# A change to a kernel

A Trainium2 kernel in raw Bass. Each change is traced through the code before it is run; then its result is given, and at the end why.

## The inputs

From the reference program:

~~~python
kernel_name = 'mk_gps_d1_gnn_r32_90b7ad'
~~~

The reference program's inputs, by name, type and shape:

~~~text
x: float32 [3125, 256]
src: int32 [50000]
dst: int32 [50000]
L0_gnn_W1: float32 [256, 512]
L0_gnn_b1: float32 [512]
L0_gnn_g1: float32 [512]
L0_gnn_bt1: float32 [512]
L0_gnn_W2: float32 [512, 256]
L0_gnn_b2: float32 [256]
L0_gnn_g2: float32 [256]
L0_gnn_bt2: float32 [256]
L0_gnn_eps_gin: float32 []
L0_mix_Wq: float32 [4, 256, 256]
L0_mix_Wk: float32 [4, 256, 256]
L0_mix_Wv: float32 [4, 256, 256]
L0_mix_Wo: float32 [4, 256, 256]
L0_mix_bo: float32 [4, 256]
L0_mix_ln1_g: float32 [4, 256]
L0_mix_ln1_b: float32 [4, 256]
L0_mix_W1: float32 [4, 256, 1024]
L0_mix_b1: float32 [4, 1024]
L0_mix_W2: float32 [4, 1024, 256]
L0_mix_b2: float32 [4, 256]
L0_mix_ln2_g: float32 [4, 256]
L0_mix_ln2_b: float32 [4, 256]
L0_ffn_router_w: float32 [8, 256]
L0_ffn_w1: float32 [8, 256, 256]
L0_ffn_b1: float32 [8, 256]
L0_ffn_w2: float32 [8, 256, 256]
L0_ffn_b2: float32 [8, 256]
~~~

## The kernel

This version passes the check below. Parts that the changes do not touch are left out, as marked.

~~~python
from contextlib import ExitStack
import concourse.bass as bass
from concourse import mybir
F32 = mybir.dt.float32
F16 = mybir.dt.float16
I32 = mybir.dt.int32
U32 = mybir.dt.uint32
ALU = mybir.AluOpType
ACT = mybir.ActivationFunctionType
AX = mybir.AxisListType.X
ds = bass.ds
N, D, L, E = 3125, 256, 4, 8
P = 128
TT = 125
TG = 5
GT = TT * TG
NG = N // GT
NT = N // TT
KC = D // P
FF = 4 * D
FC = FF // P
HEADS, DH = 8, 32
SCALE = DH ** -0.25
EPS = 1e-5
EDGES = 50000
ER = EDGES // TT
# ... lines 27 to 33 stand in the diff
GF = 2 * D
GC = GF // P
W_UP = 64.0
K_UP = 256.0
C_DOWN = 1.0 / (W_UP * K_UP)
PARTS = ((0, 375), (375, 250))
PAIRS = ((0, 250), (250, 250), (500, 125))
PASSES = ((0, 0), (0, 1), (1, 0))
QV0, K0, WO0, WA = 0, KC * 2 * D, KC * 3 * D, 2050
W10, W20, WB = 0, KC * FF, 4100
WAS, WBS = WA // NG, WB // NG
NPRM = 6 * KC + FC
MWC = 8195
MWS = MWC // NG
def build(nc, a):
    ctx = ExitStack()
    with ctx:
        def sb(name, shape, dt):
            return ctx.enter_context(nc.sbuf_tensor(name, shape, dt))
        def sem(name):
            return ctx.enter_context(nc.semaphore(name))
        X = sb("X", [TT, NT * D], F32)
        Z = sb("Z", [TT, (NT + 1) * D], F32)
        ft32 = sb("FT", [P, KC * N], F32)[:, :]
        FT = ft32.bitcast(F16).rearrange("p (s c n) -> p s c n", s=2, c=KC)
        KV = sb("KV", [P, 12800], F32)
        WAs = sb("WAs", [P, 2, WA], F16)
        wb32 = sb("WBs", [P, WB], F32)[:, :]
        hid32 = sb("HID", [P, FC * GT], F32)[:, :]
        WBs = wb32.bitcast(F16).rearrange("p (s n) -> p s n", s=2)
        HID = hid32.bitcast(F16).rearrange("p (s c n) -> p s c n", s=2, c=FC)
        H1 = sb("H1", [TT, TG, D], F32)
        QS = sb("QS", [TT, TG, D], F32)
        H2 = QS
        QN = sb("QN", [TT, TG, D], F32)
        STA = sb("STA", [P, WAS], F32)
        STB = sb("STB", [P, WBS], F32)
        BIAS = sb("BIAS", [2 * L, 2 * D], F16)
        SEL = sb("SEL", [2 * L, L, TT], F16)
        PRM = sb("PRM", [P, NPRM], F32)
        PR0 = sb("PR0", [P, 2 * KC], F32)
        IDF = sb("IDF", [P, P], F32)
        MASK = sb("MASK", [P, P], F32)
        EPSB = sb("EPSB", [TT, 2], F32)
        EXPO = sb("EXPO", [P, 8], F32)
        QMX = sb("QMX", [TT, TG, HEADS], F32)
        QSUM = sb("QSUM", [TT, TG, HEADS], F32)
        RINV = sb("RINV", [TT, TG, HEADS], F32)
        KMX = sb("KMX", [P, KC, 3], F32)
        KM = sb("KM", [P, KC], F32)
        NKB = sb("NKB", [P, KC], F32)
        KDIF = sb("KDIF", [P, KC], F32)
        FAC = sb("FAC", [P, KC], F32)
        KSG = sb("KSG", [P, KC, 3], F32)
        KS = sb("KS", [P, KC], F32)
        RKS = sb("RKS", [P, KC], F32)
        CTXA = hid32[:, 3500:3500 + KC * P].rearrange("p (c n) -> p c n", c=KC)
        CTXM = hid32[:, 3200:3200 + KC * P].rearrange("p (c n) -> p c n", c=KC)
        CTX = hid32[:, 4000:4000 + KC * P].bitcast(F16).rearrange("p (s c n) -> p s c n", s=2, c=KC)
        M = sb("M", [P, 2, KC, D], F16)
        V0 = 11400
        V = KV[:TT, V0:V0 + TG * D].bitcast(F16).rearrange("p (s n) -> p s n", s=2)
        KE = hid32[:, 0:KC * GT].rearrange("p (c n) -> p c n", c=KC)
        KT = hid32[:TT, KC * GT:KC * GT + 2 * TG * P].bitcast(F16).rearrange(
            "p (s m j c) -> p s m j c", s=2, m=KC, j=TG)
        XIN = QS
        DSTI, DSTF = KV[:TT, 0:ER].bitcast(I32), KV[:TT, ER:2 * ER]
        EDGI = hid32[:, 2750:2750 + NT + 1].bitcast(I32)
        EDGF = sb("EDGF", [P, NT + 1], F32)[:, :]
        JUNK = KV[:TT, 2 * ER:2 * ER + NT * ER // 2].bitcast(F16).rearrange("p (t n) -> p t n", t=NT)
        XNH = KV[:TT, 12800 - N // TT * D:12800].bitcast(F16)
        ONES = hid32[:, 2800:2800 + P]
        CNT = sb("CNT", [TT, NT + 1], F32)
        SEG = sb("SEG", [P, NT + 1], F32)
        SEGI = sb("SEGI", [P, NT + 1], I32)
        GRI = sb("GRI", [P, NT], I32)
        GRF = hid32[:, 2400:2400 + 5 * (NT + 1)].rearrange("p (k t) -> p k t", k=5)
        KIDI = sb("KIDI", [P, 2], I32)
# ... lines 112 to 157 left out
        class Unit:
            def __init__(self, k):
# ... lines 160 to 164 left out
                self.stats = sem(f"ln{k}_stats")
# ... lines 166 to 168 left out
                self.turned = sem(f"ln{k}_turned")
                self.hi = sem(f"ln{k}_hi")
                self.lo = sem(f"ln{k}_lo")
        UX, U1, U2, U3 = Unit("x"), Unit("1"), Unit("2"), Unit("3")
        names = """edge_consts dst_float list_step bn_step x_loaded xn_hl_hi xn_hl_lo xn_stored z_init ctx_scl fac ctx_turned k_sum consts consts0 prm0_loaded prm_loaded wa_loaded wa_used wa_split wb_loaded wb_used wb_split k_mm k_max v_hi q_max qv_mm qv_evac q_exp q_sum q_rinv q_norm q_turned q_hi q_lo ke ke_turned kt_hi kt_lo ctx_zero ctx_mm ctx_acc ctx_lo m_mm m_hi m_lo ao_mm ao_evac f1_mm g_hi g_lo f2_mm f2_evac eps_ready out_stored held dst_loaded cnt cnt_mm g_list list_ready consts1 bias_step oh_loc oh_done agg_mm agg_add gw_loaded zs z_turned zt t_mm t_evac t_stat bn_mv bn_b xhl_loaded xhl_used th_relu th_hi th_lo y_mm y_evac y_stat r_relu r_turned x1 x_in_loaded x_in_used x_plus mw_loaded mw_used mw_split rw_lo x_tok log_mm log rt comb cbg cb_turned ct cb_mm cb_add e1_mm eg_hi eg_lo e2_mm e_out""".split()
        S = {n: sem(n) for n in names}
# ... lines 175 to 177 left out
        def by_twos(engine, body):
            with engine.Fori(0, NG // 2) as i:
# ... lines 180 to 182 left out
        def hold(engine, semaphore, value):
            engine.wait_ge(semaphore, value)
            engine.sem_inc(S["held"], 1)
# ... lines 186 to 190 left out
        def _(sp):
            sp.dma_start(X[:, 0:TG * D].rearrange("p (j d) -> p j d", j=TG),
                         a["x"][0:GT, :].rearrange("(j p) d -> p j d", j=TG)).then_inc(S["x_loaded"], 16)
# ... lines 194 to 197 left out
            def load_x(g):
                sp.dma_start(X[:, ds(g * (TG * D), TG * D)].rearrange("p (j d) -> p j d", j=TG),
                             a["x"].rearrange("(g j p) d -> g p j d", g=NG, j=TG)[ds(g, 1)]
                             .rearrange("a p j d -> p (a j) d")).then_inc(S["x_loaded"], 16)
# ... lines 202 to 212 left out
            with sp.Fori(0, NG - 1) as g:
                sp.wait_ge(S["x_loaded"], 16 * g + 16)
                load_x(g + 1)
            with sp.Fori(0, NG - 1) as g:
# ... lines 217 to 228 left out
            with sp.Fori(0, L) as l:
                sp.wait_ge(U1.lo, 15 * l + 13)
# ... lines 231 to 238 left out
                with sp.Fori(1, NG) as g:
# ... lines 240 to 244 left out
                with sp.Fori(0, NG - 1) as g:
# ... lines 246 to 255 left out
            with sp.Fori(0, NG) as g:
# ... lines 257 to 267 left out
            with sp.Fori(0, NG) as g:
                sp.wait_ge(S["mw_used"], g + 1)
                sp.dma_start(STM, a["mw"][:, ds(g, 1), :].rearrange("p a c -> p (a c)")).then_inc(S["mw_loaded"], 16)
            with sp.Fori(0, NG) as g:
# ... lines 272 to 277 left out
        def _(pool):
# ... lines 279 to 282 left out
            def rstd(U, u):
                hold(pool, U.moments, (u + 1) * TG)
# ... lines 285 to 306 left out
            rstd(UX, 0)
# ... lines 308 to 312 left out
            hold(pool, S["consts1"], 1)
# ... lines 314 to 324 left out
            def split_a(i, g):
                hold(pool, S["wa_split"], 3 * i + 1)
# ... lines 327 to 330 left out
                hold(pool, S["wa_split"], 3 * i + 3)
                pool.sem_inc(S["wa_used"], 1)
            def split_b(i, g):
                hold(pool, S["wb_split"], 3 * i + 1)
# ... lines 335 to 338 left out
                hold(pool, S["wb_split"], 3 * i + 3)
                pool.sem_inc(S["wb_used"], 1)
            with pool.Fori(0, NG - 1) as g:
                rstd(UX, g + 1)
                rstd(U1, g)
                split_a(g, g)
            rstd(U1, NG - 1)
            split_a(NG - 1, NG - 1)
            def gathers(n, slots):
                for r in slots:
                    pool.wait_ge(idx_loaded[r], 16 * n + 16)
                    hold(pool, S["agg_mm"], n * RING + r + 1)
# ... lines 351 to 355 left out
            hold(pool, S["xn_stored"], 16 * NG)
            gathers(0, range(EXTRA))
            with pool.Fori(0, L) as l:
# ... lines 359 to 369 left out
                with pool.Fori(1, NG) as g:
# ... lines 371 to 373 left out
                gathers(l * NG, range(4, RING))
                with pool.Fori(0, NG - 1) as g:
                    n = l * NG + g
                    gathers(n + 1, range(0, 4))
                    rstd(U2, n + 1)
                    gathers(n + 1, range(4, RING))
                    rstd(U1, n + NG)
                    split_a(n + NG, g)
                split_a(l * NG + 2 * NG - 1, NG - 1)
                gathers(l * NG + NG, range(EXTRA))
                rstd(U1, l * NG + 2 * NG - 1)
            def bn_scales(i, chunks, g0, b0):
                pool.wait_ge(S["bn_mv"], (GC, GC + KC)[i])
                pool.tensor_scalar(BVE[:, 0, :chunks], BMV[:, :chunks, 1], 1.0, EPS, ALU.mult, ALU.add).then_inc(S["bn_step"], 1)
                pool.wait_ge(S["bn_step"], 4 * i + 1)
                pool.tensor_tensor(BVE[:, 1, :chunks], BVE[:, 0, :chunks], EXPO[:, :chunks], ALU.pow).then_inc(S["bn_step"], 1)
                pool.wait_ge(S["bn_step"], 4 * i + 2)
                pool.tensor_tensor(BVE[:, 2, :chunks], BVE[:, 1, :chunks], GPR[:, g0:g0 + chunks], ALU.mult).then_inc(S["bn_step"], 1)
                pool.wait_ge(S["bn_step"], 4 * i + 3)
                pool.tensor_tensor(BVE[:, 0, :chunks], BVE[:, 2, :chunks], BMV[:, :chunks, 0], ALU.mult).then_inc(S["bn_step"], 1)
                pool.wait_ge(S["bn_step"], 4 * i + 4)
                pool.tensor_tensor(BVE[:, 3, :chunks], GPR[:, b0:b0 + chunks], BVE[:, 0, :chunks], ALU.subtract).then_inc(S["bn_b"], 1)
            pool.wait_ge(S["gw_loaded"], 80)
            pool.tensor_scalar(RWF[:, 1, :], RWF[:, 0, :], W_UP, 0.0, ALU.mult, ALU.add).then_inc(S["rw_lo"], 1)
            pool.wait_ge(S["rw_lo"], 1)
            pool.tensor_copy(RW[:, 0, :], RWF[:, 1, :]).then_inc(S["rw_lo"], 1)
            pool.wait_ge(S["rw_lo"], 2)
            pool.tensor_tensor(RW[:, 1, :], RWF[:, 1, :], RW[:, 0, :], ALU.subtract).then_inc(S["rw_lo"], 1)
            hold(pool, U1.h, (L + 1) * NT)
            pool.sem_inc(S["x_in_used"], 1)
            with pool.Fori(0, NG) as g:
                xg = X[:, ds(g * TG * D, TG * D)].rearrange("p (j d) -> p j d", j=TG)
                pool.wait_ge(S["x_in_loaded"], 16 * g + 16)
                pool.tensor_tensor(xg, xg, XIN[:, :, :], ALU.add).then_inc(S["x_plus"], 1)
                hold(pool, S["x_plus"], g + 1)
                pool.sem_inc(S["x_in_used"], 1)
            bn_scales(0, GC, GC, 2 * GC)
            bn_scales(1, KC, 3 * GC + KC, 3 * GC + 2 * KC)
            def add_tokens(g):
                xg = X[:, ds(g * TG * D, TG * D)].rearrange("p (j d) -> p j d", j=TG)
                pool.wait_ge(U3.h, (g + 1) * TG)
                pool.tensor_tensor(xg, xg, H1[:, :, :], ALU.add).then_inc(S["x_tok"], 1)
            rstd(U3, 0)
            with pool.Fori(1, NG) as g:
                add_tokens(g - 1)
                rstd(U3, g)
            add_tokens(NG - 1)
        @block.tensor
        def _(pe):
            pe.sem_inc(S["q_turned"], 1)
            pe.sem_inc(S["ke_turned"], 2)
            pe.sem_inc(S["ctx_mm"], 2)
            for c in ("y_mm", "cb_mm"):
                pe.sem_inc(S[c], 1)
            pe.sem_inc(S["r_turned"], 1)
            pe.sem_inc(S["z_turned"], 1)
            pe.sem_inc(S["agg_mm"], RING)
            for U in (U1, U2, U3):
                pe.sem_inc(U.turned, 1)
            def turn(U, u, H, free, pairs=(0, 1, 2)):
                for i in pairs:
                    off, w = PAIRS[i]
                    pe.wait_ge(U.h, u * TG + (2 * i + 2 if i < 2 else TG))
                    if i in free:
                        pe.wait_ge(*free[i])
                    for t in range(w // TT):
                        for c in range(KC):
                            last = pe.transpose(PT[:, i % 2, c * 250 + t * TT:c * 250 + (t + 1) * TT],
                                                H[:, 2 * i + t, c * P:(c + 1) * P], IDF[:TT, :TT])
                    last.then_inc(U.turned, 1)
            def mm3(out, lhs, rhs, chunks, more=False):
                for k in range(chunks):
                    for s, (x, y) in enumerate(PASSES):
                        last = pe.matmul(out, lhs(x, k), rhs(y, k), start=(k == 0 and s == 0),
                                         stop=(not more and k == chunks - 1 and s == len(PASSES) - 1))
                return last
            pe.wait_ge(S["consts"], 10)
            turn(U1, 0, H1, {2: (U1.lo, 2)})
            pe.wait_ge(S["cnt"], NT - 1)
            pe.matmul(TM[:, 0, 0:NT + 1], ONES[:TT], CNT[:, :], start=True, stop=True).then_inc(S["cnt_mm"], 1)
            turn(U1, 1, H1, {0: (U1.lo, 4), 2: (U1.lo, 5)})
            pe.wait_ge(S["g_list"], 6)
            pe.matmul(TM[:, 1, :], ONES, DIAG.rearrange("p w h n -> p (w h n)"), start=True, stop=True).then_inc(S["cnt_mm"], 1)
            pe.wait_ge(S["list_ready"], 3)
            with pe.Fori(2, NG - 1) as g:
                turn(U1, g, H1, {0: (U1.lo, g * 3 + 1), 2: (U1.lo, g * 3 + 2)})
            def bias(out, l, w):
                return pe.matmul(out, SEL[:, ds(l, 1), :].rearrange("p a c -> p (a c)"), BIAS[:, w * D:(w + 1) * D],
                                 start=False, stop=True)
            def k_product(l, g, n):
                pe.wait_ge(U1.lo, 3 * n + 4)
                pe.wait_ge(S["kt_lo"], KC * n + KC)
                for m in range(KC):
                    for p, (off, w) in enumerate(PARTS):
                        mm3(FFP[:, 2 * m + p, :w],
                            lambda x, k: WAs[:, x, K0 + k * D + m * P:K0 + k * D + (m + 1) * P],
                            lambda y, k: ft(y, k, g * GT + off, w), KC).then_inc(S["k_mm"], 1)
            def qv_product(l, g, n, tiles=range(TG)):
                for j in tiles:
                    if j != 1:
                        pe.wait_ge(S["qv_evac"], n * TG + 1 + (j - 1 if j else 0))
                    mm3(TM[:TT, j % 2, :], lambda x, k: ft(x, k, g * GT + j * TT, TT),
                        lambda y, k: WAs[:, y, QV0 + k * 2 * D:QV0 + (k + 1) * 2 * D], KC).then_inc(S["qv_mm"], 1)
            def turn_q(n, pairs=(0, 1, 2)):
                for i in pairs:
                    off, w = PAIRS[i]
                    pe.wait_ge(S["q_norm"], n * TG + (2 * i + 2 if i < 2 else TG) + 1)
                    if i != 1:
                        pe.wait_ge(S["q_lo"], n * 3 + 1 + (1 if i else 0))
                    for t in range(w // TT):
                        for c in range(KC):
                            last = pe.transpose(PT[:, i % 2, c * 250 + t * TT:c * 250 + (t + 1) * TT],
                                                QN[:, 2 * i + t, c * P:(c + 1) * P], IDF[:TT, :TT])
                    last.then_inc(S["q_turned"], 1)
            def attention_out(l, g, n, first, second):
                for j in range(TG):
                    if j == 0:
                        pe.wait_ge(*first)
                        pe.wait_ge(S["q_lo"], 3 * n + 4)
                    if j == 1:
                        pe.wait_ge(*second)
                    if j > 1:
                        pe.wait_ge(S["ao_evac"], n * TG + j)
                    mm3(TM[:TT, j % 2, :D], lambda x, k: ft(x, k, g * GT + j * TT, TT),
                        lambda y, k: M[:, y, k, :], KC, more=True)
                    bias(TM[:TT, j % 2, :D], l, 0).then_inc(S["ao_mm"], 1)
            def aggregate(n, u, free):
                pe.wait_ge(S["oh_done"], n * RING + u + 1)
                pe.wait_ge(*free)
                pe.wait_ge(gathered[u], 16 * EC * n + 16 * EC)
                for c in range(EC):
                    for s in range(2):
                        last = pe.matmul(TM[:TT, u % 2, :D], OH[:, u, c, :], GAT[:, u, c, s * D:(s + 1) * D],
                                         start=(c == 0 and s == 0), stop=(c == EC - 1 and s == 1))
                last.then_inc(S["agg_mm"], 1)
            def ff1(l, g, n, free):
                pe.wait_ge(U2.lo, 3 * n + 4)
                for m in range(FC):
                    if m >= 2:
                        pe.wait_ge(S["g_lo"], 16 * n + 2 * m - 2 + 1)
                    for p, (off, w) in enumerate(PARTS):
                        mm3(FFP[:, 2 * (m % 2) + p, :w],
                            lambda x, k: WBs[:, x, W10 + k * FF + m * P:W10 + k * FF + (m + 1) * P],
                            lambda y, k: ft(y, k, g * GT + off, w), KC).then_inc(S["f1_mm"], 1)
                    u = m - 1
                    if 0 <= u < RING:
                        aggregate(n, u, free if u < 2 else (S["agg_add"], n * RING + u))
            def ff2(l, n, j, free=None):
                if free is not None:
                    pe.wait_ge(*free)
                if j == 0:
                    pe.wait_ge(S["g_lo"], 16 * n + 17)
                elif j > 1:
                    pe.wait_ge(S["f2_evac"], n * TG + j)
                mm3(TM[:TT, j % 2, :D], lambda x, k: HID[:, x, k, j * TT:(j + 1) * TT],
                    lambda y, k: WBs[:, y, W20 + k * D:W20 + (k + 1) * D], FC, more=True)
                bias(TM[:TT, j % 2, :D], l, 1).then_inc(S["f2_mm"], 1)
            def step(l, g, n, free, before, after):
                ff1(l, g, n, free)
                banks = [(S["agg_add"], (n + 1) * RING), (S["agg_add"], (n + 1) * RING + 1)]
                if before:
                    turn(U1, n + NG - 1, H1, {0: (U2.lo, 3 * n + 4), 2: (U1.lo, 3 * (n + NG - 1) + 2)}, (0, 1))
                if after:
                    attention_out(l, g + 1, n + 1, *banks)
                    banks = [(S["ao_evac"], (n + 2) * TG + 1), None]
                if before:
                    turn(U1, n + NG - 1, H1, {2: (U1.lo, 3 * (n + NG - 1) + 2)}, (2,))
# ... lines 541 to 543 left out
                if after:
                    turn(U2, n + 1, H2, {0: (U1.lo, 3 * (n + NG) + 1), 2: (U2.lo, 3 * (n + 1) + 2)}, (0, 1))
                ff2(l, n, 3)
                if after:
                    turn(U2, n + 1, H2, {0: (U1.lo, 3 * (n + NG) + 1), 2: (U2.lo, 3 * (n + 1) + 2)}, (2,))
                ff2(l, n, 4)
            with pe.Fori(0, L) as l:
# ... lines 551 to 557 left out
                def context(n):
                    pe.wait_ge(U1.lo, 3 * (l * NG + NG) + 1)
# ... lines 560 to 572 left out
                turn(U1, u4, H1, {0: (U2.lo, 3 * l * NG + 1)}, (0, 1))
                turn_k(l * NG, 0)
                qv_product(l, 0, l * NG, (2,))
                turn(U1, u4, H1, {2: (U1.lo, 3 * u4 + 2)}, (2,))
                turn_k(l * NG, 1)
                qv_product(l, 0, l * NG, (3, 4))
                with pe.Fori(1, NG) as g:
# ... lines 580 to 606 left out
                turn(U2, n0, H2, {0: (U1.lo, 3 * (n0 + NG) + 1), 2: (U2.lo, 3 * n0 + 2)})
                step(l, 0, n0, (S["ao_evac"], (n0 + 1) * TG + 1), False, True)
                with pe.Fori(1, NG - 1) as g:
# ... lines 610 to 614 left out
            def turn_z(g):
                for i, (off, w) in enumerate(PAIRS):
                    pe.wait_ge(S["zs"], g + 1)
                    pe.wait_ge(S["zt"], 3 * g + 1 + (1 if i == 2 else 0))
                    for t in range(w // TT):
                        for c in range(KC):
                            last = pe.transpose(PT[:, i % 2, c * 250 + t * TT:c * 250 + (t + 1) * TT],
                                                H1[:, 2 * i + t, c * P:(c + 1) * P], IDF[:TT, :TT])
# ... lines 623 to 669 left out
            def logits(g):
                pe.wait_ge(U3.lo, 3 * g + 4)
# ... lines 672 to 680 left out
            for g in range(NG):
                free = {0: (U3.lo, 3 * g + 1), 2: (U3.lo, 3 * g + 2)}
                turn(U3, g, H1, free, (0, 1))
                if g + 2 < NG:
                    turn_r(g + 2, g % 2)
                turn(U3, g, H1, free, (2,))
# ... lines 687 to 725 left out
            def expert_group(g, last):
# ... lines 727 to 734 left out
                with pe.Fori(1, E // 2 - 1) as h:
# ... lines 736 to 746 left out
            with pe.Fori(0, NG - 1) as g:
# ... lines 748 to 750 left out
        def _(act):
# ... lines 752 to 756 left out
            def ln_hi(U, u, g, scale, bias, pairs=(0, 1, 2)):
                for i in pairs:
                    off, w = PAIRS[i]
                    act.wait_ge(U.turned, 3 * u + i + 2)
# ... lines 761 to 769 left out
            def rows_of_xn(g):
                for j in range(TG):
                    act.wait_ge(UX.h, g * TG + j + 1)
# ... lines 773 to 783 left out
            count_edges(range(1, NA))
            rows_of_xn(1)
            split_hi_a(1, 1)
            ln_hi(U1, 0, 0, PR0[:, 0:KC], PR0[:, KC:2 * KC])
            count_edges(range(NA, NT))
            with act.Fori(2, NG) as g:
                rows_of_xn(g)
                split_hi_a(g, g)
                ln_hi(U1, g - 1, g - 1, PR0[:, 0:KC], PR0[:, KC:2 * KC])
# ... lines 793 to 799 left out
            def phase_a(l, g, n, with_q):
# ... lines 801 to 822 left out
                def early(pairs):
                    if with_q:
                        q_hi(g - 1, n - 1, pairs)
                    else:
                        ln_hi(U1, n + NG - 1, NG - 1, PRM[:, 16:18], PRM[:, 18:20], pairs)
# ... lines 828 to 846 left out
                hold(act, S["f2_evac"], l * NG * TG + 1)
# ... lines 848 to 857 left out
            hold(act, S["xn_stored"], 16 * NG)
            with act.Fori(0, L) as l:
                n0 = l * NG
                phase_a(l, 0, n0, False)
                with act.Fori(1, NG) as g:
# ... lines 863 to 865 left out
                hold(act, S["m_mm"], l + 1)
# ... lines 867 to 873 left out
                with act.Fori(1, NG - 1) as g:
                    n = l * NG + g
                    gelu(n)
                    ln_hi(U1, n + NG - 1, g - 1, PRM[:, 0:2], PRM[:, 2:4])
# ... lines 878 to 880 left out
                ln_hi(U1, n0 + 2 * NG - 2, NG - 2, PRM[:, 0:2], PRM[:, 2:4])
# ... lines 882 to 907 left out
            def gnn2(g, u, last):
                if not last:
                    relu_hi(g + 1, 1 - u)
                for m in range(KC):
                    for p, (off, w) in enumerate(PARTS):
                        hold(act, S["y_mm"], 4 * g + 2 * m + p + 2)
# ... lines 914 to 917 left out
            hold(act, S["bn_b"], 1)
# ... lines 919 to 921 left out
            hold(act, S["th_lo"], NG * GC)
# ... lines 923 to 926 left out
            def mw_hi(g):
                hold(act, S["mw_loaded"], 16 * g + 16)
                act.activation(MW[:, 0, ds(g * MWS, MWS)], STM, ACT.Copy, scale=W_UP).then_inc(S["mw_split"], 1)
            def tokens_hi(g):
                for i, (off, w) in enumerate(PAIRS):
                    act.wait_ge(U3.turned, 3 * g + i + 2)
                    act.activation(FT[:, 0, :, ds(g * GT + off, w)],
                                   PT[:, i % 2, 0:500].rearrange("p (c w) -> p c w", c=KC)[:, :, :w],
                                   ACT.Copy).then_inc(U3.hi, 1)
            relu_out(0, 0)
            relu_out(1, 1)
            mw_hi(0)
            hold(act, S["r_turned"], TG + 1)
            relu_out(2, 0)
            for g in range(NG):
                tokens_hi(g)
                if g + 3 < NG:
                    hold(act, S["r_turned"], (g + 2) * TG + 1)
                    relu_out(g + 3, (g + 1) % 2)
                if g + 1 < NG:
                    mw_hi(g + 1)
            act.wait_ge(S["rt"], 2)
            act.activation(RT[:, 1, :, :], RT[:, 0, :, :], ACT.Exp).then_inc(S["rt"], 1)
            def combine_up(g):
                act.wait_ge(S["cb_turned"], g + 1)
                act.wait_ge(S["cb_mm"], g * TG + 1)
                act.activation(CT[:, 0:4 * TT], PT[:E, 0, 0:4 * TT], ACT.Copy).then_inc(S["ct"], 1)
                act.activation(CT[:, 4 * TT:GT], PT[:E, 1, 0:TT], ACT.Copy).then_inc(S["ct"], 1)
            def expert_gelu(g, e, q):
                x = g * E + e
                for m in range(KC):
                    for p, (off, w) in enumerate(PARTS):
                        ps = FFP[:, 2 * m + p, :w]
                        hold(act, S["e1_mm"], 4 * x + 2 * m + p + 1)
                        act.activation(HID[:, 0, 2 * q + m, off:off + w], ps, ACT.Gelu,
                                       bias=EB1[:, ds(e * KC + m, 1)], scale=1 / W_UP).then_inc(S["eg_hi"], 1)
                        act.activation(ps, ps, ACT.Gelu, bias=EB1[:, ds(e * KC + m, 1)],
                                       scale=1 / W_UP).then_inc(S["eg_hi"], 1)
            def expert_group(g, last):
                with act.Fori(0, E // 2 - 1) as h:
                    expert_gelu(g, h * 2 + 1, 1)
                    expert_gelu(g, h * 2 + 2, 0)
                if not last:
                    combine_up(g + 1)
                expert_gelu(g, E - 1, 1)
                if not last:
                    expert_gelu(g + 1, 0, 0)
            expert_gelu(0, 0, 0)
            combine_up(0)
            with act.Fori(0, NG - 1) as g:
                expert_group(g, False)
            expert_group(NG - 1, True)
        @block.vector
        def _(v):
            for s, c in (("qv_evac", 1), ("q_lo", 1), ("kt_lo", 2), ("ctx_acc", 2), ("ao_evac", 1),
                         ("f2_evac", 1), ("g_lo", 1)):
                v.sem_inc(S[s], c)
            v.sem_inc(U1.lo, 1)
            v.sem_inc(U2.lo, 1)
            v.sem_inc(U3.lo, 1)
            v.sem_inc(S["oh_loc"], RING)
            v.sem_inc(S["agg_add"], 1)
            v.sem_inc(S["k_sum"], 1)
            for c in ("x1", "log", "cb_add", "e_out", "mw_used"):
                v.sem_inc(S[c], 1)
            v.sem_inc(S["eg_lo"], 4)
            def stats(U, u, src):
                for j in range(TG):
                    v.bn_stats(U.ST[:, j, :], src(j)).then_inc(U.stats, 1)
                hold(v, U.stats, u * TG + TG)
                for j in range(TG):
                    v.bn_aggr(U.MV[:, j, :], U.ST[:, j, :]).then_inc(U.moments, 1)
            def norm(U, u, src, dst):
                v.wait_ge(U.scales, 3 * u + 3)
                for j in range(TG):
                    v.tensor_scalar(dst(j), src(j), U.RS[:, j:j + 1], U.MR[:, j:j + 1], ALU.mult,
                                    ALU.subtract).then_inc(U.h, 1)
            def ln_lo(U, u, g, pairs=(0, 1, 2)):
                for i in pairs:
                    off, w = PAIRS[i]
                    v.wait_ge(U.hi, 12 * u + 4 * (i + 1))
                    v.tensor_tensor(FT[:, 1, :, ds(g * GT + off, w)],
# ... lines 1009 to 1022 stand in the diff
                    v.wait_ge(S["xn_hl_hi"], g * TG + j + 1)
# ... lines 1024 to 1038 stand in the diff
            v.tensor_copy(SEG[:, :], SEGI[:, :]).then_inc(S["list_step"], 1)
            v.wait_ge(S["list_step"], 2)
            v.tensor_tensor(GRF[:, 0, 0:NT], SEG[:, 1:NT + 1], SEG[:, 0:NT], ALU.subtract).then_inc(S["list_step"], 1)
            v.wait_ge(S["list_step"], 3)
            v.tensor_scalar(GRI[:, :], GRF[:, 0, 0:NT], 1 / EG, (EG - 1) / (2 * EG), ALU.mult, ALU.add).then_inc(S["list_step"], 1)
            v.wait_ge(S["list_step"], 4)
            v.tensor_copy(GRF[:, 1, 0:NT], GRI[:, :]).then_inc(S["list_step"], 1)
            v.memset(GRF[:, 4, :], 1.0).then_inc(S["list_step"], 1)
            v.memset(GRF[:, 3, 0:1], 0.0).then_inc(S["list_step"], 1)
            v.wait_ge(S["list_step"], 7)
            v.tensor_tensor_scan(GRF[:, 2, 0:NT], GRF[:, 4, 0:NT], GRF[:, 1, 0:NT], 0.0, ALU.mult, ALU.add)\
                .then_inc(S["list_step"], 1)
            v.wait_ge(S["list_step"], 8)
            v.scalar_tensor_tensor(GRF[:, 3, 1:NT + 1], GRF[:, 2, 0:NT], -float(EG), SEG[:, 1:NT + 1], ALU.mult, ALU.add)\
                .then_inc(S["list_step"], 1)
            v.wait_ge(S["list_step"], 9)
            v.tensor_tensor(GRF[:, 0, 0:NT], GRF[:, 3, 1:NT + 1], GRF[:, 3, 0:NT], ALU.subtract).then_inc(S["list_step"], 1)
            v.wait_ge(S["consts"], 10)
            v.tensor_scalar(KIDX[:, 1, :], KIDX[:, 0, :], float(EG), None, ALU.mult).then_inc(S["list_step"], 1)
            v.wait_ge(S["list_step"], 10)
            for h in range(2):
                v.tensor_scalar(GMK[:, h, 0, :], GRF[:, 2, 0:NT], KIDX[:, 0, h:h + 1], None, ALU.is_le).then_inc(S["list_step"], 1)
                v.wait_ge(S["list_step"], 11 + 2 * h + 1)
                v.tensor_tensor(GMK[:, h, 1, :], GMK[:, h, 0, :], GRF[:, 0, 0:NT], ALU.mult).then_inc(S["list_step"], 1)
            v.wait_ge(S["list_step"], 15)
            for h in range(2):
                v.tensor_reduce(LSF[:, h, 1:2], GMK[:, h, 0, :], AX, ALU.add).then_inc(S["list_step"], 1)
                v.tensor_reduce(LSF[:, h, 0:1], GMK[:, h, 1, :], AX, ALU.add).then_inc(S["list_step"], 1)
            v.wait_ge(S["list_step"], 19)
            v.tensor_tensor(KIDX[:, 0, :], LSF[:, :, 0], KIDX[:, 1, :], ALU.add).then_inc(S["list_step"], 1)
            v.wait_ge(S["list_step"], 20)
            v.tensor_scalar(LSF[:, :, 0], KIDX[:, 0, :], float(EDGES), None, ALU.min).then_inc(S["g_list"], 1)
            v.wait_ge(S["cnt"], NT - 1)
            v.wait_ge(S["g_list"], 1)
            for w in range(2):
                for h in range(2):
                    v.tensor_scalar(DIAG[:, w, h, :], IDF[:, :], LSF[:, h, w:w + 1], None, ALU.mult).then_inc(S["g_list"], 1)
            v.wait_ge(S["prm0_loaded"], 48)
            v.tensor_scalar(BSF[:, 0:D], BSF[:, 0:D], W_UP, None, ALU.mult).then_inc(S["bias_step"], 1)
            v.tensor_reduce(EVEN[:, 0:1], IDF[:2 * L, 0:2 * L].rearrange("p (l w) -> p w l", w=2)[:, 0, :], AX, ALU.add).then_inc(S["bias_step"], 1)
            v.tensor_reduce(EVEN[:, 1:2], IDF[:2 * L, 0:2 * L].rearrange("p (l w) -> p w l", w=2)[:, 1, :], AX, ALU.add).then_inc(S["bias_step"], 1)
            v.wait_ge(S["bias_step"], 3)
            v.tensor_copy(BSH, BSF).then_inc(S["bias_step"], 1)
            v.wait_ge(S["bias_step"], 4)
            v.tensor_tensor(BSR, BSF, BSH, ALU.subtract).then_inc(S["bias_step"], 1)
            v.wait_ge(S["bias_step"], 5)
            v.tensor_scalar(BSR, BSR, EVEN[:, 1:2], None, ALU.mult).then_inc(S["bias_step"], 1)
            v.wait_ge(S["bias_step"], 6)
            v.scalar_tensor_tensor(BIAS[:, :], BSH, EVEN[:, 0:1], BSR, ALU.mult, ALU.add).then_inc(S["g_list"], 1)
            v.wait_ge(S["cnt_mm"], 2)
            v.tensor_copy(LROW[0:1, :], TM[0:1, 1, :]).then_inc(S["list_ready"], 1)
# ... lines 1090 to 1100 stand in the diff
                v.tensor_scalar(LOC[:, u, :], IDXR[:, u, :].rearrange("p (c w) -> p w c", w=2)[:, 1, :],
                                TBF[:, ds(n * RING + u, 1)], None, ALU.subtract).then_inc(S["oh_loc"], 1)
                v.wait_ge(S["agg_mm"], n * RING + u + 1)
                v.wait_ge(S["oh_loc"], (n + 1) * RING + u + 1)
                for c in range(EC):
                    last = v.tensor_scalar(OH[:, u, c, :], IOTA[:, :], LOC[:, u, c:c + 1], None, ALU.is_equal)
                last.then_inc(S["oh_done"], 1)
            def sums(n, u):
                tile = v.value_load(LROW[0:1, ds(256 + (n * RING + u), 1)], min_val=0, max_val=NT)
                z = Z[:, ds(tile * D, D)]
                v.wait_ge(S["agg_mm"], (n + 1) * RING + u + 1)
                v.wait_ge(S["agg_add"], n * RING + u + 1)
                v.tensor_tensor(z, TM[:TT, u % 2, :D], z, ALU.add).then_inc(S["agg_add"], 1)
            def q_lo(g, n, pairs=(0, 1, 2)):
                for i in pairs:
                    off, w = PAIRS[i]
                    v.wait_ge(S["q_hi"], 3 * n + i + 1)
                    v.scalar_tensor_tensor(FT[:, 1, :, ds(g * GT + off, w)],
                                           PT[:, i % 2, 0:500].rearrange("p (c w) -> p c w", c=KC)[:, :, :w], W_UP,
                                           FT[:, 0, :, ds(g * GT + off, w)], ALU.mult, ALU.subtract)\
                        .then_inc(S["q_lo"], 1)
            def kt_lo(n, m):
                v.wait_ge(S["kt_hi"], KC * n + m + 1)
                v.scalar_tensor_tensor(KT[:, 1, m, :, :], KTP[m], K_UP, KT[:, 0, m, :, :], ALU.mult, ALU.subtract)\
                    .then_inc(S["kt_lo"], 1)
            def ctx_add(n):
                for m in range(KC):
                    v.wait_ge(S["ctx_mm"], KC * n + m + 3)
                    v.wait_ge(S["ctx_scl"], KC * n + m + 1)
                    v.tensor_tensor(CTXA[:, m, :], PT[:, m, :P], CTXA[:, m, :], ALU.add).then_inc(S["ctx_acc"], 1)
            def phase_a(l, g, n, with_q):
                for m in range(KC):
                    for p, (off, w) in enumerate(PARTS):
                        v.wait_ge(S["k_mm"], 4 * n + 2 * m + p + 1)
                        v.tensor_reduce(KMX[:, m, p:p + 1], FFP[:, 2 * m + p, :w], AX, ALU.max).then_inc(S["k_max"], 1)
                v.wait_ge(S["ctx_zero"], 3 * l + 3)
                v.wait_ge(S["k_max"], 8 * n + 4)
                v.tensor_reduce(KM[:, :], KMX[:, :, :], AX, ALU.max).then_inc(S["k_max"], 1)
                v.wait_ge(S["k_max"], 8 * n + 5)
                v.tensor_tensor(KDIF[:, :], KMX[:, :, 2], KM[:, :], ALU.subtract).then_inc(S["k_max"], 1)
                v.tensor_scalar(NKB[:, :], KM[:, :], -SCALE / W_UP, None, ALU.mult).then_inc(S["k_max"], 1)
                v.wait_ge(S["k_max"], 8 * n + 6)
                v.tensor_copy(KMX[:, :, 2], KM[:, :]).then_inc(S["k_max"], 1)
                if with_q:
                    ctx_add(n - 1)
                v.wait_ge(S["fac"], n + 1)
                for m in range(KC):
                    v.wait_ge(S["ctx_acc"], KC * n + m + 1)
                    v.tensor_scalar(CTXA[:, m, :], CTXA[:, m, :], FAC[:, m:m + 1], None, ALU.mult).then_inc(S["ctx_scl"], 1)
                v.wait_ge(S["k_sum"], 2 * n + 1)
                v.tensor_tensor(KSG[:, :, 2], KS[:, :], FAC[:, :], ALU.mult).then_inc(S["k_sum"], 1)
                def qv(j):
                    if j == 0:
                        v.wait_ge(S["q_norm"], n * TG + 1)
                    q = TM[:TT, j % 2, 0:D].rearrange("p (h c) -> p h c", h=HEADS)
                    v.wait_ge(S["v_hi"], n * TG + j + 1)
                    v.tensor_reduce(QMX[:, j, :], q, AX, ALU.max).then_inc(S["q_max"], 1)
                    v.tensor_tensor(V[:, 1, j * D:(j + 1) * D], TM[:TT, j % 2, D:2 * D], V[:, 0, j * D:(j + 1) * D],
                                    ALU.subtract)
                    v.wait_ge(S["q_max"], n * TG + j + 1)
                    v.tensor_tensor(QS[:, j, :].rearrange("p (h c) -> p h c", h=HEADS), q,
                                    QMX[:, j, :].unsqueeze(2).to_broadcast([TT, HEADS, DH]), ALU.subtract)\
                        .then_inc(S["qv_evac"], 1)
                def q_sum(i):
                    j0, j1 = ((0, 3), (3, TG))[i]
                    v.wait_ge(S["q_exp"], n * TG + j1)
                    v.tensor_reduce(QSUM[:, j0:j1, :].rearrange("p j h -> p (j h)"),
                                    QS[:, j0:j1, :].rearrange("p j (h c) -> p (j h) c", h=HEADS),
                                    AX, ALU.add).then_inc(S["q_sum"], 1)
                    v.wait_ge(S["q_sum"], 2 * n + i + 1)
                    v.reciprocal(RINV[:, j0:j1, :], QSUM[:, j0:j1, :]).then_inc(S["q_rinv"], 1)
                def early(pairs):
                    if with_q:
                        q_lo(g - 1, n - 1, pairs)
                    else:
                        ln_lo(U1, n + NG - 1, NG - 1, pairs)
                qv(0)
                if with_q:
# ... lines 1179 to 1201 left out
            def tile_stats(U, u, g, evac, n, j):
                hold(v, evac, n * TG + j + 2)
                v.bn_stats(U.ST[:, j, :], X[:, ds(g * (TG * D) + j * D, D)]).then_inc(U.stats, 1)
            def moments(U, u):
                hold(v, U.stats, u * TG + TG)
                for j in range(TG):
                    v.bn_aggr(U.MV[:, j, :], U.ST[:, j, :]).then_inc(U.moments, 1)
            def normalise(U, u, g, H):
                v.wait_ge(U.turned, 3 * u + 1)
                norm(U, u, lambda j: X[:, ds(g * (TG * D) + j * D, D)], lambda j: H[:, j, :])
# ... lines 1212 to 1216 left out
            def step(g, n, before, after, first=False):
# ... lines 1218 to 1220 left out
                st1 = lambda j: tile_stats(U1, n + NG, g, S["f2_evac"], n, j)
                lo1 = lambda i: ln_lo(U1, n + NG - 1, g - 1, (i,)) if before else None
                lo2 = lambda i: ln_lo(U2, n + 1, g + 1, (i,)) if after else None
                for m in range(FC):
                    gelu_lo(n, m)
                    if m == 0 and before:
                        normalise(U1, n + NG - 1, g - 1, H1)
# ... lines 1228 to 1231 left out
                    if 3 <= m <= 5 and after:
                        one_hot(n + 1, m - 3)
                if after:
# ... lines 1235 to 1252 left out
                if after:
# ... lines 1254 to 1257 left out
                if after:
# ... lines 1259 to 1263 left out
                if after:
# ... lines 1265 to 1271 left out
                moments(U1, n + NG)
            for u in range(EXTRA):
                one_hot(0, u)
            with v.Fori(0, L) as l:
# ... lines 1276 to 1280 left out
                with v.Fori(1, NG) as g:
# ... lines 1282 to 1305 left out
                ln_lo(U2, n0, 0)
                step(0, n0, False, True, True)
                with v.Fori(1, NG - 1) as g:
# ... lines 1309 to 1313 left out
                normalise(U1, n4 + NG, NG - 1, H1)
            v.wait_ge(U1.h, (L + 1) * NT)
            hold(v, S["agg_add"], L * NG * RING + 1)
            def z_copy(g):
                v.wait_ge(S["z_turned"], 3 * g + 1)
                v.tensor_copy(H1[:, :, :], Z[:, ds(g * (TG * D), TG * D)].rearrange("p (j d) -> p j d", j=TG)).then_inc(S["zs"], 1)
            def gnn1(g, u, last):
                if not last:
                    z_copy(g + 1)
                for m in range(GC):
                    for p, (off, w) in enumerate(PARTS):
                        hold(v, S["t_evac"], 8 * g + 2 * m + p + 5)
# ... lines 1326 to 1332 left out
            def gnn2(g, u, last):
                if not last:
                    th_lo(g + 1, 1 - u)
                for m in range(KC):
                    for p, (off, w) in enumerate(PARTS):
                        hold(v, S["y_evac"], 4 * g + 2 * m + p + 5)
# ... lines 1339 to 1343 left out
            hold(v, S["agg_add"], UNITS + 1)
# ... lines 1345 to 1348 left out
            hold(v, S["bn_b"], 1)
# ... lines 1350 to 1355 left out
            hold(v, S["bn_mv"], GC + KC)
# ... lines 1357 to 1361 left out
            def tokens_lo(g, pairs):
                for i in pairs:
                    off, w = PAIRS[i]
                    v.wait_ge(U3.hi, 3 * g + i + 1)
                    v.tensor_tensor(FT[:, 1, :, ds(g * GT + off, w)],
                                    PT[:, i % 2, 0:500].rearrange("p (c w) -> p c w", c=KC)[:, :, :w],
                                    FT[:, 0, :, ds(g * GT + off, w)], ALU.subtract).then_inc(U3.lo, 1)
# ... lines 1369 to 1376 left out
            def last_norm(g, before, following, after_that):
                v.wait_ge(U3.turned, 3 * g + 1)
                v.wait_ge(S["x_tok"], g + 1)
                norm(U3, g, tile_of(g), lambda j: H1[:, j, :])
                if following:
                    hold(v, S["x1"], (g + 2) * TG + 1)
                    stats(U3, g + 1, tile_of(g + 1))
# ... lines 1384 to 1386 left out
                if before:
# ... lines 1388 to 1393 left out
            hold(v, S["x1"], TG + 1)
            stats(U3, 0, tile_of(0))
# ... lines 1396 to 1398 left out
            with v.Fori(1, NG - 2) as g:
# ... lines 1400 to 1447 left out
            hold(v, S["comb"], 1)
# ... lines 1449 to 1464 left out
            def expert_step(g, e, following, q):
                lo = lambda m, p: expert_lo(*following, q, m, p) if following else None
                lo(0, 0)
                expert_out(g, e, 0)
                lo(0, 1)
                expert_out(g, e, 1)
                expert_out(g, e, 2)
                lo(1, 0)
                lo(1, 1)
# ... lines 1474 to 1482 left out
            def expert_group(g, last):
# ... lines 1484 to 1494 left out
                with v.Fori(1, E // 2 - 1) as h:
# ... lines 1496 to 1505 left out
            with v.Fori(0, NG - 1) as g:
# ... lines 1507 to 1554 left out
~~~

## The check

Each version is built for the chip and then run in the instruction-level simulator with its race detector on. The run must end, and the outputs must be finite and agree with the reference within bounds. A version can fail by a data race, a semaphore race, a deadlock, NaN or inf, wrong values, a read of memory that it has not written, or a refusal by the build. The simulator fills memory that was never written with NaN and refuses most reads of bytes that still belong to an earlier tile. The race detector takes semaphore waits and drains, with what follows from them, as order. Queue order serves between TensorE's matmuls and transposes, except in the row-tile case below; on another engine it does not order a compute instruction's write after an earlier compute instruction's read, whatever the distance. It also counts as data races, when nothing orders them, two engines on one PSUM bank and 32-partition quadrant, reads included; two matmuls from different row tiles of one tiling mode into one bank and quadrant; and two Pool instructions in which different Q7 cores both read or both write the same 16 partitions, the cores being counted from each operand's start partition. A wait on an engine's compute instruction covers its earlier compute instructions. Most reads of SBUF or PSUM bytes last written under another tensor's name are refused, padding included.

## Change 1, to the kernel above

~~~diff
--- before.py
+++ after.py
@@ -27,7 +27,7 @@
 EC = 4
 EG = EC * P
 UNITS = EDGES // EG + NT
-NA = 14
+NA = 15
 RING = 6
 EXTRA = UNITS - L * NG * RING
 assert 0 < EXTRA <= 2
@@ -1009,14 +1009,15 @@
                                     PT[:, i % 2, 0:500].rearrange("p (c w) -> p c w", c=KC)[:, :, :w],
                                     FT[:, 0, :, ds(g * GT + off, w)], ALU.subtract).then_inc(U.lo, 1)
             tile_of = lambda g: lambda j: X[:, ds(g * (TG * D) + j * D, D)]
-            def first_norms(g, before, after):
+            def norm_x(g):
                 norm(UX, g, tile_of(g), tile_of(g))
-                if after:
-                    hold(v, S["x_loaded"], 16 * g + 32)
-                    stats(UX, g + 1, tile_of(g + 1))
-                if before:
-                    v.wait_ge(U1.turned, 3 * (g - 1) + 1)
-                    norm(U1, g - 1, tile_of(g - 1), lambda j: H1[:, j, :])
+            def stats_x(g):
+                hold(v, S["x_loaded"], 16 * g + 16)
+                stats(UX, g, tile_of(g))
+            def norm_1(g):
+                v.wait_ge(U1.turned, 3 * g + 1)
+                norm(U1, g, tile_of(g), lambda j: H1[:, j, :])
+            def stats_1(g):
                 hold(v, UX.h, (g + 1) * TG)
                 stats(U1, g, tile_of(g))
                 for j in range(TG):
@@ -1024,15 +1025,28 @@
                     last = v.tensor_tensor(XNH[:, ds(g * (TG * 2 * D) + (j * 2 * D + D), D)], tile_of(g)(j),
                                            XNH[:, ds(g * (TG * 2 * D) + j * 2 * D, D)], ALU.subtract)
                 last.then_inc(S["xn_hl_lo"], 1)
-                if before:
-                    ln_lo(U1, g - 1, g - 1)
-            hold(v, S["x_loaded"], 16)
-            stats(UX, 0, tile_of(0))
+            def first_norms(g, load=True, more=True):
+                ln_lo(U1, g - 1, g - 1, (0,))
+                if more:
+                    norm_x(g + 1)
+                ln_lo(U1, g - 1, g - 1, (1,))
+                if load:
+                    stats_x(g + 2)
+                ln_lo(U1, g - 1, g - 1, (2,))
+                norm_1(g)
+                if more:
+                    stats_1(g + 1)
+            stats_x(0)
             v.wait_ge(S["dst_loaded"], 16)
             v.tensor_copy(DSTF, DSTI).then_inc(S["dst_float"], 1)
-            first_norms(0, False, True)
-            with v.Fori(1, 3) as g:
-                first_norms(g, True, True)
+            norm_x(0)
+            stats_x(1)
+            stats_1(0)
+            norm_x(1)
+            stats_x(2)
+            norm_1(0)
+            stats_1(1)
+            first_norms(1)
             v.wait_ge(S["cnt_mm"], 1)
             v.tensor_scalar(SEGI[:, :], TM[:, 0, 0:NT + 1], 0.5, EDGES / 2, ALU.mult, ALU.add).then_inc(S["list_step"], 1)
             v.wait_ge(S["list_step"], 1)
@@ -1090,11 +1104,10 @@
             v.tensor_scalar(TBF[:, :], TM[:, 1, 256:512], float(TT), None, ALU.mult).then_inc(S["list_ready"], 1)
             hold(v, S["list_ready"], 2)
             v.sem_inc(S["list_ready"], 1)
-            with v.Fori(3, NG - 1) as g:
-                first_norms(g, True, True)
-            first_norms(NG - 1, True, False)
-            v.wait_ge(U1.turned, 3 * (NG - 1) + 1)
-            norm(U1, NG - 1, tile_of(NG - 1), lambda j: H1[:, j, :])
+            with v.Fori(2, NG - 2) as g:
+                first_norms(g)
+            first_norms(NG - 2, False)
+            first_norms(NG - 1, False, False)
             hold(v, S["z_init"], NT)
             def one_hot(n, u):
                 hold(v, idx_loaded[u], 16 * n + 16)
~~~

### Trace

1. The diff, in order.
 - Hunk 1: `NA` goes from 14 to 15, the split point of ACT's two `count_edges` calls.
 - Hunk 2: `first_norms` is broken into `norm_x`, `stats_x`, `norm_1` and `stats_1`. These touch X, H1, XNH and the UX/U1 statistics tiles, with `UX.stats`, `UX.moments`, `UX.h`, `U1.turned`, `U1.h` and `xn_hl_lo`.
 - Hunk 3: a new `first_norms(g, load, more)` interleaves `ln_lo(U1, g - 1, ...)` (reads PT, writes FT, increments `U1.lo`) with the parts. A straight prologue plus `first_norms(1)` replaces `first_norms(0)` and `Fori(1, 3)`.
 - Hunk 4: after the list section come `Fori(2, NG - 2)`, `first_norms(NG - 2, False)` and `first_norms(NG - 1, False, False)`.

2. `NA`. ACT runs `count_edges(range(1,NA))`, then `rows_of_xn(1)`, `split_hi_a(1, 1)`, `ln_hi(U1, 0, ...)`, then `count_edges(range(NA, NT))`. With NT = 25 the union is 1..24 for either value, so `cnt` collects the same increments from these two calls. The body of `count_edges` is left out. No printed line names 14 as a literal. Only the position of one count relative to `rows_of_xn(1)` moves.

3. Trip list on the Vector engine. NG = 3125 / 625 = 5. The order is:
 - prologue: `stats_x(0)`, `norm_x(0)`, `stats_x(1)`, `stats_1(0)`, `norm_x(1)`, `stats_x(2)`, `norm_1(0)`, `stats_1(1)`;
 - `first_norms(1)`: ln_lo(0) in three pieces, `norm_x(2)`, `stats_x(3)`, `norm_1(1)`, `stats_1(2)`;
 - the list section;
 - `first_norms(2)`: ln_lo(1), `norm_x(3)`, `stats_x(4)`, `norm_1(2)`, `stats_1(3)`;
 - `first_norms(3, False)`: ln_lo(2), `norm_x(4)`, `norm_1(3)`, `stats_1(4)`;
 - `first_norms(4, False, False)`: ln_lo(3), `norm_1(4)`.
 Every group gets each part once, and ln_lo(4) stays with the later phase, as before.

4. Are ST and MV overwritten while still being read? `stats_x(2)` rewrites `UX.ST` after the `bn_aggr` of group 1 read it. `norm_x(1)` stands between and waits `v.wait_ge(U.scales, 3 * u + 3)` = 6. Pool's `rstd` reaches that only after `hold(pool, U.moments, (u + 1) * TG)` = 10, which is all five `bn_aggr`. The same holds for U1, because `norm_1(0)` precedes `stats_1(1)`. These are ordered.

5. Can Pool overwrite RS/MR under a norm? `rstd(UX, 2)` waits `UX.moments` 15, incremented by `stats_x(2)`, which follows `norm_x(1)` on the same engine; a wait on an engine's compute instruction covers its earlier compute instructions. `rstd(U1, 1)` waits for `stats_1(1)`, issued after `norm_1(0)`. This closes too.

6. Is Pool's order compatible? Pool runs `rstd(UX,g+1)`, `rstd(U1,g)`, `split_a(g,g)`. Vector's `norm_x(1)` needs `rstd(UX,1)`, fed by `stats_x(1)`. `norm_1(0)` needs `rstd(U1,0)`, fed by `stats_1(0)`. `norm_x(2)` needs `rstd(UX,2)`, fed by `stats_x(2)`, after `split_a(0,0)`, which involves ACT's split, whose body is left out. No printed line there depends on a later Vector instruction.

7. First trips of `U1.lo`. At the start `v.sem_inc(U1.lo, 1)` gives 1. PE's `turn(U1, 0, H1, {2: (U1.lo, 2)})` transposes pairs 0 and 1 after `norm_1(0)`, and pair 2 needs one ln_lo piece. Vector's `ln_lo(U1, 0, 0, (0,))` waits `U1.hi` 4, which ACT supplies after `U1.turned` 2. That raises `U1.lo` to 2, PE turns pair 2, and the remaining pieces bring `U1.lo` to 4. `norm_1(1)` then waits `U1.turned` 4 (1 + 3), which is reached. `stats_1(2)` needs `xn_hl_hi` up to 15 from ACT's `rows_of_xn(2)`, after its remaining counts. `first_norms(1)` can finish.

8. What does the list section require of PE? PE's printed, unbroken sequence is: `v`-fed `S["cnt"]` wait at 24, the first count matmul (`cnt_mm` 1), then `turn(U1, 1, H1, {0: (U1.lo, 4), 2: (U1.lo, 5)})`, then `pe.wait_ge(S["g_list"], 6)`, then the DIAG matmul (`cnt_mm` 2). The 24 counts come from ACT rather than Vector, a correction to the word used for that wait.

9. Vector's side: `v.wait_ge(S["cnt_mm"], 1)` passes, the SEG/GRF chain runs, and `g_list` reaches 6: 1 from the LSF minimum, 4 from DIAG, 1 from BIAS. Next comes `v.wait_ge(S["cnt_mm"], 2)` before `v.tensor_copy(LROW[0:1, :], TM[0:1, 1, :])`. Vector stops there until PE's second matmul completes.

10. Can PE reach that matmul? In the turn of group 1, pair 0 needs `U1.lo` 4 and has it. Pair 1 has no entry in `free` and runs. Pair 2 needs `U1.lo` 5. The value is 1 + 3 = 4. The fifth increment is the first piece of ln_lo(1), issued by `ln_lo(U1, g - 1, g - 1, (0,))` with g = 2, and that is in `with v.Fori(2, NG - 2) as g:`, behind the wait on `cnt_mm` 2. PE waits for Vector's ln_lo(1), and Vector waits for PE's second matmul.

11. Was there another source for the fifth increment? In the version before, `Fori(1, 3)` ran g = 1 and g = 2 ahead of the list section, so ln_lo(0) and ln_lo(1) brought `U1.lo` to 7 first. The new prologue has only ln_lo(0) ahead of it. The printed increments of `U1.lo` are the initial `sem_inc` and `ln_lo`'s `then_inc(U.lo, 1)`, both on Vector. Any further Vector instruction follows the blocked wait. The Trainium skill's overview describes each engine as having its own instruction stream and synchronizing through semaphores, so nothing else releases either engine.

12. Remaining places: `first_norms(3, False)` skips `stats_x(5)`, and `first_norms(4, False, False)` skips `norm_x(5)` and `stats_1(5)`, so there is no out-of-range group. The removed trailing `norm(U1, NG - 1, ...)` is supplied by `norm_1(4)`, which waits `U1.turned` 13 as before. No new operand kinds appear.

13. Weighing: statistics reuse, Pool order and indices close. The cycle in step 10 holds on every schedule: PE needs `U1.lo` 5 with 4 available, and Vector needs `cnt_mm` 2 with 1 available. The forecast is a deadlock around the list section, before any output.

Verdict before the run: it deadlocks (chance of passing: 3 in 100).

### Result

The version deadlocked.

~~~text
DeadlockException: Deadlock detected!
simulate(): machine quiescent with 15 timeline(s) still parked — deadlock:
  Core 0: PE waits for DVE, DVE waits for PE.
  The program has branches, so an instruction said to be still to come may never run.
  Core 0: PE is stuck at I-1335 (Matmult, kernel.py:441): ln1_lo (Sem113) is 4 and must be >= 5. DVE I-7661 (TensorTensor, kernel.py:1008) would add 1, but comes 6 instructions after I-7650, where DVE is stuck; 17 more instructions would add to it.
  Core 0: DVE is stuck at I-7650 (TensorCopy, kernel.py:1103): cnt_mm (Sem187) is 1 and must be >= 2. PE I-1338 (Matmult, kernel.py:456) would add 1, but comes 2 instructions after I-1335, where PE is stuck.
  Core 0: ACT is stuck at I-11984 (FusedRegOps, just before kernel.py:763): ln1_turned (Sem111) is 6 and must be >= 7. PE I-1336 (Matmult, kernel.py:441) would add 1, but comes 1 instruction after I-1335, where PE is stuck; 12 more instructions would add to it.
  Core 0: PL is stuck at I-661 (EventSemaphore, just
~~~

## Trying a fix

Step 10 found this fault: PE at `ln1_lo` 4, needing 5, is the third pair of `turn(U1, 1, ...)`; DVE at `cnt_mm` 1, needing 2, is the `LROW` copy. Only that pair must follow PE's DIAG matmul, so the repair moves it alone.

~~~diff
--- before.py
+++ after.py
@@ -452,7 +452,8 @@
             pe.wait_ge(S["cnt"], NT - 1)
             pe.matmul(TM[:, 0, 0:NT + 1], ONES[:TT], CNT[:, :], start=True, stop=True).then_inc(S["cnt_mm"], 1)
-            turn(U1, 1, H1, {0: (U1.lo, 4), 2: (U1.lo, 5)})
+            turn(U1, 1, H1, {0: (U1.lo, 4)}, (0, 1))
             pe.wait_ge(S["g_list"], 6)
             pe.matmul(TM[:, 1, :], ONES, DIAG.rearrange("p w h n -> p (w h n)"), start=True, stop=True).then_inc(S["cnt_mm"], 1)
+            turn(U1, 1, H1, {2: (U1.lo, 5)}, (2,))
             pe.wait_ge(S["list_ready"], 3)
             with pe.Fori(2, NG - 1) as g:
~~~

PE now needs only `U1.lo` 4 before the DIAG matmul, which raises `cnt_mm` to 2. Vector then leaves the list section and the first piece of `ln_lo(1)` gives 5. `norm_1(2)` still waits for `U1.turned` 7, and the order of pairs and all counts stay the same. The later groups recount without a cycle. The remaining risk lies in left-out bodies that may share memory with the list section. Chance of passing: 86 in 100.

The patched version passed the check.

The run confirms that the cycle is gone: the patched version ends with values inside the bounds, though it was not run on a chip. The patch cures the fault with no added wait, and keeps the new Vector order. It gives up the transposes of pair 2 of group 1 ahead of the DIAG matmul. Issuing only the first piece of `ln_lo` for group 1 before the list section is another place where the cycle could be broken, but that version was not run. The `NA` edit was not tested alone.

## Why change 1 failed

The deciding rule is that a set of semaphore waits must be satisfiable in each engine's program order. It rests on the code and the message; the Trainium skill's page on hangs lists an unsatisfiable set of waits as a cause of kernel hangs, so a chip would hang too. Before the change, `Fori(1, 3)` ran `ln_lo` for groups 0 and 1 ahead of the list section, which gave `U1.lo` 7 and covered PE's wait.

The trace in hindsight. The forecast was right, and by the real cause. Steps 10 and 11 decided it and hold: one finds the cycle, the other rules out another source of the increment. Steps 2 and 6 leaned partly on left-out bodies (`count_edges`, ACT's split). ACT stands at `ln1_turned` because PE has not finished pair 2, so the result also shows that the first trips of step 7 complete. Steps 4 and 5, on buffer reuse, are supported by the patched version, which leaves the DVE order unchanged and passes.

To carry over. When a change moves increments past a block in which their engine waits for another engine, recount the semaphore at that block and compare it with each wait the other engine must pass before it can release the block.
